# A change to a kernel

A Trainium2 kernel in raw Bass. Each change is traced through the code before it is run; then its result is given, and at the end why.

## The inputs

The reference program's inputs, by name, type and shape:

~~~text
x: float32 [16, 64, 64, 128]
L0_conv_wf0: float32 [128, 128]
L0_conv_uf0: float32 [128, 128]
L0_conv_bf0: float32 [128]
L0_conv_wf1: float32 [128, 128]
L0_conv_uf1: float32 [128, 128]
L0_conv_bf1: float32 [128]
L0_conv_wi: float32 [128, 128]
L0_conv_ui: float32 [128, 128]
L0_conv_bi: float32 [128]
L0_conv_wo: float32 [128, 128]
L0_conv_uo: float32 [128, 128]
L0_conv_bo: float32 [128]
L0_conv_wc: float32 [128, 128]
L0_conv_uc: float32 [128, 128]
L0_conv_bc: float32 [128]
L1_attn_gamma: float32 [128]
L1_attn_beta: float32 [128]
L1_attn_w_qkv: float32 [128, 384]
L1_attn_w_out: float32 [128, 128]
L1_attn_b_out: float32 [128]
L1_attn_conv_w: float32 [8, 1, 33, 1]
L1_ffn_W: float32 [128, 128]
L1_ffn_V: float32 [128, 128]
L1_ffn_gamma: float32 [128]
L1_ffn_beta: float32 [128]
~~~

## The kernel

This version passes the check below. Parts that the changes do not touch are left out, as marked.

~~~python
from contextlib import ExitStack
import concourse.bass as bass
from concourse import mybir
F32 = mybir.dt.float32
BF16 = mybir.dt.bfloat16
ALU = mybir.AluOpType
ACT = mybir.ActivationFunctionType
AX = mybir.AxisListType
P = 128
B = 16
G = 64
C = 128
TOK = G * G
NT = TOK // P
SETS = 2
LANES = B // SETS
CHAINS = 2
# ... lines 18 to 22 left out
STEPS = 192
SLOT = G + 1
# ... lines 25 to 29 left out
    def sb(self, name, shape, dt=F32):
        return self.ctx.enter_context(self.nc.sbuf_tensor(name, shape, dt))
    def ps(self, name, shape, dt=F32):
        return self.ctx.enter_context(self.nc.psum_tensor(name, shape, dt))
    def sem(self, name):
        return self.ctx.enter_context(self.nc.semaphore(name))
def strided(start, dims):
    return bass.AP(tensor=start.tensor, offset=start.offset, ap=[start.ap[0], *dims])
def make_identity(pool, ident, sem):
    pool.memset(ident[:, :], 0.0).then_inc(sem, 1)
# ... lines 40 to 46 stand in the diff
        xin = [m.sb(f"gn_x{s}", [P, NT, C]) for s in range(SETS)]
        D = [m.sb(f"gn_skew{q}", [P, STEPS * G]) for q in range(DB)]
        ident = m.sb("gn_ident", [P, P])
        avg = m.sb("gn_avg", [P, P])
        stats = [m.sb(f"gn_stats{k}", [P, 8, 6]) for k in range(2)]
        mv = m.sb("gn_mv", [P, 2])
        gmean = m.sb("gn_gmean", [P, 1])
        dev = m.sb("gn_dev", [P, 1])
        spread = m.sb("gn_spread", [P, 1])
        veps = m.sb("gn_veps", [P, 1])
        rstd = m.sb("gn_rstd", [P, 1])
        minus_half = m.sb("gn_minus_half", [P, 1])
# ... lines 59 to 74 stand in the diff
            return strided(D[q][:, (PERIOD * s + 4 * k) * G:(PERIOD * s + 4 * k) * G + 1],
                           [[G, 4], [G + 1, G], [G * NT, 2]])
        def image(q, s):
            return strided(D[q][:, PERIOD * s * G:PERIOD * s * G + 1], [[G + 1, G], [G, G]])
        block = ctx.enter_context(nc.Block())
        @block.sync
        def _(sp):
            for k in range(NK):
                lane, s = k // SETS, k % SETS
                if k >= SETS:
                    sp.wait_ge(s_turned, 8 * (k - 1))
                sp.dma_start(xin[s][:, :, :], x[8 * s + lane].rearrange("(p n) c -> p n c", n=NT)).then_inc(s_load[s], 16)
        @block.gpsimd
        def _(pool):
            make_identity(pool, ident, s_const)
            pool.memset(avg[:, :], 1.0 / GN_GROUP).then_inc(s_const, 1)
            pool.wait_ge(s_const, 3)
            v = avg[:, :].rearrange("p (g k) -> p g k", k=GN_GROUP)
            pool.affine_select(out=v, in_=v, compare_op=ALU.is_ge, fill=0.0, base=0,
                               pattern=[[-GN_GROUP, P // GN_GROUP], [0, GN_GROUP]],
                               channel_multiplier=1).then_inc(s_const, 1)
            pool.wait_ge(s_const, 4)
            pool.affine_select(out=v, in_=v, compare_op=ALU.is_ge, fill=0.0, base=GN_GROUP - 1,
                               pattern=[[GN_GROUP, P // GN_GROUP], [0, GN_GROUP]],
                               channel_multiplier=-1).then_inc(s_const, 1)
            pool.memset(minus_half[:, :], -0.5).then_inc(s_const, 1)
            for q in range(1, DB):
                pool.memset(D[q][:, :], 0.0).then_inc(s_const, 1)
            pool.wait_ge(s_const, 6)
            for k in range(NK):
                lane, s = k // SETS, k % SETS
                pool.wait_ge(s_vec, VS * k + 5)
                pool.tensor_tensor(rstd[:, :], veps[:, :], minus_half[:, :], ALU.pow).then_inc(s_pool, 1)
                if s == SETS - 1:
                    pool.wait_ge(s_vec, VS * (k + 1))
                    pool.dma_start(skew[lane], D[lane % DB][:, :]).then_inc(s_store[lane % DB], 16)
            for q in range(DB):
                pool.wait_ge(s_store[q], 16 * len(range(q, LANES, DB)))
        @block.tensor
        def _(pe):
            pe.wait_ge(s_const, 5)
            def mean_of_groups(k):
                pe.wait_ge(s_vec, VS * k + 1)
                nc.tensor.matmul(group[:, 0:1], avg[:, :], mv[:, 0:1], start=True, stop=True).then_inc(s_group, 1)
            def spread_of_groups(k):
                pe.wait_ge(s_vec, VS * k + 4)
                nc.tensor.matmul(group[:, 0:1], avg[:, :], spread[:, :], start=True, stop=True).then_inc(s_group, 1)
            for k in range(NK):
                lane, s = k // SETS, k % SETS
                pe.wait_ge(s_load[s], 16 * (lane + 1))
                for g in range(8):
                    n = 8 * k + g
                    if n >= TB:
                        pe.wait_ge(s_copied, n - TB + 1)
# ... lines 129 to 138 left out
        def _(act):
            for k in range(NK):
                lane, s = k // SETS, k % SETS
                if lane == 0:
                    act.wait_ge(s_clear, 1)
                elif lane < DB:
                    act.wait_ge(s_const, 6 + lane)
                elif s == 0:
                    act.wait_ge(s_store[lane % DB], 16 * (lane // DB))
                for g in range(8):
                    act.wait_ge(s_stats, 8 * k + g + 1)
                    nc.scalar.copy(chunk(lane % DB, s, g), turned[(8 * k + g) % TB][:, :, :].rearrange("c n (i h) -> c n i h", h=2)
                                   ).then_inc(s_copied, 1)
        @block.vector
        def _(dve):
            nc.vector.memset(D[0][:, :], 0.0).then_inc(s_clear, 1)
            def sums(k, g):
                dve.wait_ge(s_turned, 8 * k + g + 1)
                nc.vector.bn_stats(stats[k % 2][:, g, :], turned[(8 * k + g) % TB][:, :, :].rearrange("c n t -> c (n t)")).then_inc(s_stats, 1)
            def centre(k):
                dve.wait_ge(s_group, 2 * k + 1)
                nc.vector.tensor_copy(gmean[:, :], group[:, 0:1]).then_inc(s_vec, 1)
                dve.wait_ge(s_vec, VS * k + 2)
                nc.vector.tensor_tensor(dev[:, :], mv[:, 0:1], gmean[:, :], ALU.subtract).then_inc(s_vec, 1)
                dve.wait_ge(s_vec, VS * k + 3)
                nc.vector.scalar_tensor_tensor(out=spread[:, :], in0=dev[:, :], scalar=dev[:, 0:1], in1=mv[:, 1:2],
                                               op0=ALU.mult, op1=ALU.add).then_inc(s_vec, 1)
            def variance(k):
                dve.wait_ge(s_group, 2 * k + 2)
                nc.vector.tensor_scalar(veps[:, :], group[:, 0:1], EPS, None, ALU.add).then_inc(s_vec, 1)
            def normalise(k):
                lane, s = k // SETS, k % SETS
                dve.wait_ge(s_pool, k + 1)
                nc.vector.scalar_tensor_tensor(out=shift[:, :], in0=gmean[:, :], scalar=-1.0, in1=rstd[:, :],
                                               op0=ALU.mult, op1=ALU.mult).then_inc(s_vec, 1)
                dve.wait_ge(s_vec, VS * k + 6)
                dve.wait_ge(s_copied, 8 * (k + 1))
                nc.vector.tensor_scalar(image(lane % DB, s), image(lane % DB, s), rstd[:, 0:1], shift[:, 0:1],
                                        ALU.mult, ALU.add).then_inc(s_vec, 1)
            for k in range(NK):
# ... lines 179 to 183 left out
                        variance(k - 1)
                    if k and g == 4:
                        normalise(k - 1)
                dve.drain()
                nc.vector.bn_aggr(mv[:, :], stats[k % 2][:, :, :]).then_inc(s_vec, 1)
# ... lines 189 to 194 stand in the diff
    last = min(G, (pair + 1) * 2 * WIN)
    return first, last
def rows_at(t):
    return (min(max(0, (t - PERIOD * (SETS - 1) - G + 1) // GRAIN * GRAIN), G - LEAST_DOWN),
            min(G, max(LEAST_UP, (t // GRAIN + 1) * GRAIN)))
# ... lines 200 to 205 left out
HEADS, DH, LM = 8, 16, 64
SEG = TOK // LM
PAIRS_H = HEADS // 2
GT = 4
# ... lines 210 to 221 left out
def fill_masks(pool, R, sem):
    make_identity(pool, R.ident, sem)
    mask = R.head_mask[:, :, :]
# ... lines 225 to 231 left out
VROW = HEADS * (DH + 1)
QUAD = 32
PIECE = 16 * SLOT
class Lead:
    CONST, SEL, HEAD = 12, 5, 5
    def __init__(self, m, sems):
# ... lines 238 to 242 left out
        self.half = m.sb("a_half", [P, 2, GT])
# ... lines 244 to 250 left out
        self.s_hid_rest = {k: sems.sem(f"a_hid{k}") for k in range(self.HEAD, 8)}
        self.s_xin = [sems.sem(f"a_xin{k}") for k in range(4)]
    def load_hidden(self, sp, hidden, i, piece):
        size = min(PIECE, LSTM_RUN - PIECE * piece)
        sp.dma_start(self.hid[:, PIECE * piece:PIECE * piece + size],
                     hidden[i % LANES, :, bass.ds((i // LANES) * (PERIOD * SLOT) + PIECE * piece, size)]
                     ).then_inc(self.s_hid if piece < self.HEAD else self.s_hid_rest[piece], 16)
# ... lines 258 to 260 left out
    def fill_constants(self, pool, R):
        s = self.s
        fill_masks(pool, R, s["const"])
        pool.memset(self.half[:, :, :], -0.5).then_inc(s["const"], 1)
# ... lines 265 to 275 left out
        pool.wait_ge(s["sel"], self.SEL)
JOINT = (0, 1, PAIRS - 2, PAIRS - 1)
SPLIT0, SPLIT1 = 2 * 2 * WIN, (PAIRS - 2) * 2 * WIN
HALF = G // 2
FIRST = WIN // 2
# ... lines 281 to 287 stand in the diff
    with ExitStack() as ctx:
        m = Memory(nc, ctx)
        hw = [m.sb(f"l_h{q}", [C, LANES, WIN, SLOT]) for q in range(2)]
        w = {n: m.sb("l_" + n, [C, C]) for n in W + U}
        bias = {n: m.sb("l_" + n, [C, 1]) for n in BI}
# ... lines 293 to 302 left out
        lanes = [slice(LPC * c, LPC * c + LPC) for c in range(CHAINS)]
        raw = [[m.ps(f"l_p{n}{k}", [C, 512]) for n in ("f", "c", "io")] for k in range(2)]
        def bank_of(k, g, lanes_in_bank):
            which, half = ((0, 0), (0, 1), (1, 0), (2, 0), (2, 1))[g]
            return raw[k][which][:, :].rearrange("c (a l i) -> c a l i", a=2, l=lanes_in_bank)[:, half]
        banks = [[bank_of(c, g, LPC) for g in range(5)] for c in range(CHAINS)]
        wide = [[bank_of(e, g, LANES) for g in range(5)] for e in range(2)]
# ... lines 310 to 312 left out
        s_clear = sems.sem("l_clear")
        s_x = [[sems.sem(f"l_x{c}{q}") for q in range(2)] for c in range(CHAINS)]
        s_st = [[sems.sem(f"l_store{c}{q}") for q in range(2)] for c in range(CHAINS)]
# ... lines 316 to 321 left out
        def sizes(like, u):
# ... lines 323 to 326 left out
            return slice(r0, r1), slice(r0 + 1, r1 + 1)
        def streamed(t):
            r0, r1 = joint_rows(t)
            r0, r1 = (r0, max(r1, LEAST)) if t < SPLIT0 else (min(r0, G - LEAST), r1)
            return slice(r0, r1), slice(r0 + 1, r1 + 1)
        def folded(rows):
            return slice(rows.start % HALF, rows.start % HALF + rows.stop - rows.start)
        def runs():
            looped = [p for p in range(PAIRS) if rows_of(p) == (0, G)
                      and all(cleared_row(t) == t - G for t in range(2 * WIN * p, 2 * WIN * (p + 1)))]
            lo, hi = looped[0], looped[-1] + 1
            return lo, hi
        LO, HI = runs()
        def each_pair(eng, body, joint):
# ... lines 341 to 363 left out
        def _(sp):
            def load_part(c, k0, k1, sem):
                sp.dma_start(xw[0][:, lanes[c], k0:k1, :].rearrange("c l t g -> c l (t g)"),
                             skew[c * LPC:(c + 1) * LPC, :, k0 * G:k1 * G].rearrange("l c g -> c l g")).then_inc(sem, 16)
            for c in range(CHAINS):
                load_part(c, 0, FIRST, s_w)
            for n in W:
                sp.dma_start(w[n][:, :], weights[n]).then_inc(s_w, 16)
            for c in range(CHAINS):
                load_part(c, FIRST, WIN, s_x[c][0])
            def load(p, q, c):
                sp.dma_start(xw[q][:, lanes[c], :, :].rearrange("c l t g -> c l (t g)"),
                             skew[c * LPC:(c + 1) * LPC, :, bass.ds((2 * p + q) * WIN * G, WIN * G)]
                             .rearrange("l c g -> c l g")).then_inc(s_x[c][q], 16)
# ... lines 378 to 385 left out
            def joint(p):
                for q in range(2):
                    for c in range(CHAINS):
# ... lines 389 to 391 left out
                        elif p:
# ... lines 393 to 396 left out
            sp.dma_start(A.w[:, :], wqkv).then_inc(A.s["w"], 16)
            sp.dma_start(A.gam[:, :], gamma.rearrange("(p a) -> p a", a=1)).then_inc(A.s["w"], 16)
            sp.dma_start(A.bet[:, :], beta.rearrange("(p a) -> p a", a=1)).then_inc(A.s["w"], 16)
            for q in range(2):
                sp.wait_ge(s_st[0][q], 16 * (PAIRS - 2))
            for piece in range(8):
                A.load_hidden(sp, hidden, 0, piece)
            for c in range(3):
# ... lines 405 to 410 stand in the diff
            A.fill_constants(pool, R)
            def store(p, q, c):
                pool.dma_start(hidden[c * LPC:(c + 1) * LPC, :, bass.ds((2 * p + q) * WIN * SLOT, WIN * SLOT)]
                               .rearrange("l c g -> c l g"),
                               hw[q][:, lanes[c], :, :].rearrange("c l t g -> c l (t g)")).then_inc(s_st[c][q], 16)
# ... lines 416 to 428 left out
        def _(pe):
            pe.wait_ge(s_w, 16 * (5 + CHAINS))
            pe.wait_ge(s_u, 16 * 10)
            pe.wait_ge(s_clear, 3)
            def body(p, like):
                for u in range(2 * WIN):
# ... lines 435 to 437 left out
                    for c in range(CHAINS):
                        if k == 0:
                            pe.wait_ge(s_x[c][q], 16 * p + 16)
# ... lines 441 to 452 left out
                        up, left = hprev[:, :, rows], hprev[:, :, slots]
# ... lines 454 to 457 left out
                        nc.tensor.matmul(banks[c][1][:, :, rows], w[U[1]][:, :], left, start=False, stop=True,
# ... lines 459 to 465 left out
            def joint(p):
                for u in range(2 * WIN):
# ... lines 468 to 470 left out
                    at = folded(rows)
                    bank = wide[t % 2]
# ... lines 473 to 487 left out
                    up, left = hprev[:, :, rows], hprev[:, :, slots]
# ... lines 489 to 549 left out
        def _(dve):
# ... lines 551 to 555 left out
            def body(p, like):
                for u in range(2 * WIN):
# ... lines 558 to 560 left out
                    for c in range(CHAINS):
                        at = lanes[c]
                        n, a = cells(c, t), 6 * steps(c, t)
                        up, left, mix, th = keep_up[:, at, rows], keep_left[:, at, rows], fresh[:, at, rows], tanhc[:, at, rows]
# ... lines 565 to 601 left out
            def joint(p):
                for u in range(2 * WIN):
# ... lines 604 to 607 left out
                    up, left, mix = keep_up[:, :, rows], keep_left[:, :, rows], fresh[:, :, rows]
# ... lines 609 to 636 left out
def landmark_phase(nc, sems, R, A, s_st, x, hidden, xnt, tokens, vals):
    with ExitStack() as ctx:
# ... lines 639 to 644 left out
        half, coef, plus, one, m3, sel = A.half, A.coef, A.plus, A.one, A.m3, A.sel
        s_hid, s_hid_rest, s_xin, HEAD = A.s_hid, A.s_hid_rest, A.s_xin, A.HEAD
# ... lines 647 to 673 left out
        L = m.ps("a_l", [P, 512])
# ... lines 675 to 681 left out
        SET, CONST, SEL, CTX = 12, A.CONST, A.SEL, 3
# ... lines 683 to 705 left out
        def before(p, c, k=1):
# ... lines 707 to 801 left out
        def _(pe):
# ... lines 803 to 805 left out
            def turn_hidden(i, c):
# ... lines 807 to 810 left out
                for k in range(GT):
                    mt = nc.tensor.transpose(turn[:, k, :], hrow[c % 2][:, P * k:P * k + P], R.ident[:, :])
                mt.then_inc(s["ht"], 1)
            def turn_normed(i, c):
                wait(pe, "xn", nth(i, c))
                wait(pe, "add", min(nth(i, c) + 1, NG * B))
                for k in range(GT):
                    mt = nc.tensor.transpose(turn[:, k, :], xn[:, k, :], R.ident[:, :])
# ... lines 819 to 823 left out
            def values(i, c):
                wait(pe, "kc", nth(i, c))
                for k in range(GT):
                    mt = nc.tensor.matmul(proj[:, P * k:P * k + P], xnT[c % 4][:, P * k:P * k + P], w[:, 2 * C:3 * C],
# ... lines 828 to 834 left out
            def landmark_scores(i, q):
                wait(pe, "set", SET * i + 4)
                for g in range(PAIRS_H):
                    mt = nc.tensor.matmul(L[:, P + LM * g:P + LM * g + LM], qbd[q][:, P * g:P * g + P], kl[:, :], start=True, stop=True)
# ... lines 839 to 851 left out
            def scores(i, c, q):
# ... lines 853 to 861 left out
                for k in range(GT):
                    at = 512 * c + P * k
# ... lines 864 to 868 left out
            def weigh(i, c, q):
# ... lines 870 to 872 left out
                for k in range(GT):
                    for h in range(2):
                        for g in range(PAIRS_H):
                            at = VROW * (GT * c + k) + (DH + 1) * (2 * g + h)
# ... lines 877 to 992 left out
        def _(dve):
# ... lines 994 to 999 left out
                nc.vector.tensor_tensor(t[c % 2][:, :, :], turn[:, :, :], xin[c % 4][:, :, :], ALU.add).then_inc(s["add"], 1)
# ... lines 1001 to 1009 left out
            def landmark_sums(i, c):
# ... lines 1011 to 1013 left out
                at = slice(512 // SEG * c, 512 // SEG * (c + 1))
# ... lines 1015 to 1039 left out
            def landmark_softmax(i):
# ... lines 1041 to 1045 left out
                nc.vector.tensor_tensor(R.attn2[:, bass.ds(i, 1), :, :].rearrange("p a g l -> p (a g) l"), e2x[:, :, :],
                                        rec2[:, :].unsqueeze(2).broadcast_to([P, PAIRS_H, LM]), ALU.mult).then_inc(s["set"], 1)
# ... lines 1048 to 1051 left out
            def score_shift(i, q):
                wait(dve, "lm", 3 * i + 3)
                nc.vector.tensor_scalar(m3row[q][:, :], L[:, 0:P], -1.0, None, ALU.mult).then_inc(s["set"], 1)
# ... lines 1055 to 1057 left out
            def context(i):
# ... lines 1059 to 1062 left out
                nc.vector.tensor_tensor(R.ctx[:, bass.ds(i, 1), :, :].rearrange("p a g d -> p (a g) d"), split[:, :, 0:DH],
                                        den[:, :].unsqueeze(2).broadcast_to([P, PAIRS_H, DH]), ALU.mult).then_inc(s["ctx"], 1)
# ... lines 1065 to 1095 left out
                    merge_maxima(p - 1)
            each_period(dve, slot)
            keep_context(B - 1)
            context(B - 1)
PINV_ITERS = 6
# ... lines 1101 to 1106 stand in the diff
CONST = 11
class Early:
    def __init__(self, m, sems):
        self.w = m.sb("o_wq", [C, C])
        self.wo = m.sb("o_wo", [C, C])
# ... lines 1112 to 1123 left out
        self.half = m.sb("o_half", [P, GT])
# ... lines 1125 to 1133 left out
    def load_base(self, sp, tokens, b, c):
        sp.dma_start(self.bs[c % 4][:, :, :], tokens[b, 512 * c:512 * c + 512, :].rearrange("(n p) c -> p n c", p=P)
                     ).then_inc(self.s_bl[c % 4], 16)
    def load_v(self, sp, vals, b, half, piece):
        for side in range(2):
            row = 2048 * half + 512 * piece + LM * side
            sp.dma_start(self.v[half][side][:, GT * piece:GT * piece + GT, :],
                         vals[b, row:row + 512, :].rearrange("(n p) c -> p n c", p=P)).then_inc(self.s_v[half], 16)
# ... lines 1142 to 1151 stand in the diff
        cmax = m.sb("i_cmax", [P, NCH])
        top = m.sb("i_top", [P, 2])
        tops = m.sb("i_tops", [P, 2])
        prod = m.sb("i_prod", [P, 1])
        inv = m.sb("i_inv", [P, 1])
        bank = [m.ps(f"i_bank{k}", [P, PCH, LM]) for k in range(4)]
        wide = [[m.ps(f"i_wide{k}{h}", [P, PCH // 2, 2, LM]) for h in range(2)] for k in range(2)]
        s_const = sems.sem("i_const")
        s_norm = sems.sem("i_norm")
        s_col = sems.sem("i_col")
        s_all = sems.sem("i_all")
        zeros = m.sb("i_zeros", [P, HEADS, BAND])
        s_band = sems.sem("i_band")
# ... lines 1165 to 1181 stand in the diff
                sp.dma_start(dst, src).then_inc(E.s["w"], 16)
            sp.dma_start(E.bout[:, :], b_out.rearrange("(a c) -> a c", a=1).broadcast_to([P, C])).then_inc(E.s["w"], 16)
            for c in range(4):
                E.load_tokens(sp, xnt, 0, c)
            sp.wait_ge(s_const, 1)
            sp.dma_start(band.rearrange("h p c -> p h c"), zeros[:, :, :]).then_inc(s_band, 16)
            sp.wait_ge(s_band, 16)
            for h in range(HEADS):
                diagonals = bass.AP(tensor=band.tensor, offset=band.offset + h * P * BAND + EDGE - TAPS // 2,
                                    ap=[[BAND + 1, P], [1, TAPS]])
                sp.dma_start(diagonals, taps[h:h + 1, :].broadcast_to([P, TAPS])).then_inc(s_band, 16)
            for row in (0, EDGE + TOK):
                sp.dma_start(vals[:, row:row + EDGE, :].rearrange("b p c -> p b c"),
# ... lines 1195 to 1205 stand in the diff
            pool.memset(halves[:, :], 0.0).then_inc(s_const, 1)
            pool.wait_ge(s_const, 2)
            for h in HEAD:
                pool.memset(halves[h, h], 1.0).then_inc(s_const, 1)
            pool.wait_ge(s_const, 4)
            for k in range(2):
                pool.memset(E.zb[k][:, :, :], 0.0).then_inc(E.s["const"], 1)
            pool.memset(E.half[:, :], -0.5).then_inc(E.s["const"], 1)
            pool.memset(E.eps[:, :], EPS).then_inc(E.s["const"], 1)
            pool.memset(E.one[:, :], 1.0).then_inc(E.s["const"], 1)
            pool.memset(E.m1[:, :, :], 0.0).then_inc(E.s["const"], 1)
            pool.memset(E.ind[:, :, :], 0.0).then_inc(E.s["const"], 1)
            pool.wait_ge(E.s["const"], 7)
            for k in range(2):
                for h in range(2):
                    ones = DH * (1 - h)
                    pool.memset(E.zb[k][LM * h:LM * h + LM, :, ones:ones + 1], 1.0).then_inc(E.s["const"], 1)
            for g in range(PAIRS_H):
                tile = E.ind[QUAD * g:QUAD * g + QUAD, :, :]
                pool.wait_ge(E.s["const"], CONST)
                if g:
                    pool.wait_ge(E.s["mask"], g)
                pool.affine_select(out=tile, in_=tile, compare_op=ALU.not_equal, fill=1.0, base=0,
                                   pattern=[[-1, 2], [0, LM]], channel_multiplier=1).then_inc(E.s["mask"], 1)
            pool.wait_ge(E.s["mask"], PAIRS_H)
            pool.wait_ge(s_norm, 7)
            pool.partition_all_reduce(tops[:, :], top[:, :], P, RMAX).then_inc(s_all, 1)
# ... lines 1233 to 1238 stand in the diff
            for c in range(NCH):
                if c >= 4:
# ... lines 1241 to 1310 stand in the diff
            steps = 0
            def step(ins):
                nonlocal steps
                steps += 1
                ins.then_inc(s_norm, 1)
                dve.wait_ge(s_norm, steps)
            step(nc.vector.tensor_tensor(eye[1.0][:, :], R.ident[:, 0:LM], R.ident[:, LM:2 * LM], ALU.add))
            for k in (7.0, 15.0, 3.25):
                step(nc.vector.tensor_scalar(eye[k][:, :], eye[1.0][:, :], k, None, ALU.mult))
            step(nc.vector.tensor_reduce(rsum[:, :], x, AX.X, ALU.add))
            step(nc.vector.tensor_reduce(top[:, 0:1], rsum[:, :], AX.X, ALU.max))
            for c in range(NCH):
                dve.wait_ge(s_x, c + 1)
                nc.vector.tensor_reduce(cmax[:, c:c + 1], flat(bank[c % 4][:, :, :]), AX.X, ALU.max).then_inc(s_col, 1)
            dve.wait_ge(s_col, NCH)
            step(nc.vector.tensor_reduce(top[:, 1:2], cmax[:, :], AX.X, ALU.max))
# ... lines 1327 to 1345 stand in the diff
                taken = R.ident[:, DH * (1 - h):P:QUAD]
                nc.vector.tensor_reduce(E.keep[h][:, :], taken, AX.X, ALU.add).then_inc(E.s["keep"], 1)
                dve.wait_ge(E.s["keep"], 2 * h + 1)
                nc.vector.tensor_scalar(E.keep[h][:, :], E.keep[h][:, :], -1.0, 1.0, ALU.mult, ALU.add).then_inc(E.s["keep"], 1)
            dve.wait_ge(s_z, 1)
            for q in range(2):
                nc.vector.tensor_copy(c3[:, 32 * q:32 * q + 32, :].rearrange("p n d -> p (n d)"),
                                      flat(bank[q][:, :, :])).then_inc(s_z, 1)
def output_phase(nc, sems, R, E, xnt, tokens, vals, recips, t2, wx, wx_stats):
    with ExitStack() as ctx:
        m = Memory(nc, ctx)
        w, wo, fw, bout, bands, v, xnT, bs = E.w, E.wo, E.fw, E.bout, E.bands, E.v, E.xnT, E.bs
        kb_lp, pair_mask, zb, keep, ind, m1, half, eps, one = E.kb_lp, E.pair_mask, E.zb, E.keep, E.ind, E.m1, E.half, E.eps, E.one
# ... lines 1359 to 1386 left out
        names = """merge conv convc qm qc ql lp max mt neg s1 exp pv denc pvc rec att ct add wo res
                   loss scaled based bn pow z zt ztc wxm wxc fst stats""".split()
        s = {n: sems.sem("o_" + n) for n in names}
        s.update(E.s)
        s_band, s_v, s_xl, s_bl = E.s_band, E.s_v, E.s_xl, E.s_bl
# ... lines 1392 to 1394 left out
        s_t2 = [sems.sem(f"o_t2st{k}") for k in range(2)]
# ... lines 1396 to 1414 left out
        def at(b, c):
# ... lines 1416 to 1418 left out
        def _(sp):
            def load_tokens(b, c):
                E.load_tokens(sp, xnt, b, c)
            def load_base(b, c):
                E.load_base(sp, tokens, b, c)
            def load_v(b, half, piece):
                E.load_v(sp, vals, b, half, piece)
# ... lines 1426 to 1571 left out
        def _(pe):
# ... lines 1573 to 1587 left out
            def turn_maxima(b, c):
                wait(pe, "max", GT * nth(b, c))
                for k in range(GT):
                    mt = nc.tensor.transpose(bank_l[0][:, P * k:P * k + P], m1[:, k, :], R.ident[:, :])
# ... lines 1592 to 1614 left out
            def convolve(b, c, out):
                half, pair = c // GT, c % GT
# ... lines 1617 to 1625 left out
            def turn_convolved(b, c, q):
                wait(pe, "add", nth(b, c) - 1)
                wait(pe, "wxc", nth(b, c) - 3)
                for k in range(GT):
                    mt = nc.tensor.transpose(bank_y[:, P * k:P * k + P], res[q][:, GT * (c % NG) + k, :], R.ident[:, :])
                mt.then_inc(s["ct"], 1)
            def project(b, c):
                wait(pe, "add", nth(b, c))
                wait(pe, "ztc", nth(b, c) - 2)
                for k in range(GT):
                    mt = nc.tensor.matmul(bank_x[:, k, :], oT[:, P * k:P * k + P], wo[:, :], start=True, stop=True)
                mt.then_inc(s["wo"], 1)
            def turn_normed(b, c):
                wait(pe, "z", nth(b, c))
                wait(pe, "res", min(nth(b, c) + 1, B * NG))
                for k in range(GT):
                    mt = nc.tensor.transpose(bank_x[:, k, :], z[c % 2][:, k, :], R.ident[:, :])
# ... lines 1643 to 1698 left out
        def _(act):
# ... lines 1700 to 1707 left out
            def copy_convolved(b, c, q, bank):
                half, pair = c // GT, c % GT
# ... lines 1710 to 1774 left out
        def _(dve):
# ... lines 1776 to 1798 left out
            def statistics(b, c):
                wait(dve, "wxc", nth(b, c))
                nc.vector.bn_stats(fst[:, c % NG, :], wxs[c % 2][:, :]).then_inc(s["fst"], 1)
                if c % NG == NG - 1:
                    wait(dve, "fst", nth(b, c))
                    at = b - 1 if c < 0 else b
# ... lines 1805 to 1810 left out
                nc.vector.tensor_tensor(oT[:, :], att[c % 2][:, :], bank_y[:, :], ALU.add).then_inc(s["add"], 1)
# ... lines 1812 to 1860 left out
RC = 32
# ... lines 1862 to 1864 left out
PT = RC // PIECES
FILL = 384
ROUNDS = 2
def recurrence_phase(nc, sems, t2, wx, wx_stats, ffn_v_t, gamma, beta, out):
    with ExitStack() as ctx:
# ... lines 1870 to 1876 left out
        half = m.sb("f_half", [C, 1])
        rstd = m.sb("f_rstd", [C, 1])
        scale = m.sb("f_scale", [C, 1])
# ... lines 1880 to 1891 left out
        s_const = sems.sem("f_const")
# ... lines 1893 to 1895 left out
        s_t2 = [sems.sem(f"f_t2{q}") for q in range(2)]
        s_norm = sems.sem("f_norm")
# ... lines 1898 to 1959 left out
        def _(dve):
# ... lines 1961 to 1979 left out
            def add(T, q):
# ... lines 1981 to 1983 left out
                for g in range(GR):
                    dve.wait_ge(s_turn, TURN0 + GR * T + g + 1)
                    at = slice(4 * g, 4 * g + 4)
# ... lines 1987 to 1996 left out
        def _(pe):
# ... lines 1998 to 2000 left out
            def lay(T, q, k, piece):
                if piece == 0 and k == 0:
                    pe.wait_ge(s_norm, T + 1)
                at = slice(RC * k + PT * piece, RC * k + PT * piece + PT)
# ... lines 2005 to 2010 left out
            def turn(T, q, b):
# ... lines 2012 to 2014 left out
                for h in range(P // QUAD):
                    rows = slice(QUAD * h, QUAD * h + QUAD)
                    mt = nc.tensor.matmul(turned[g % 2][rows, b % 4, :], y[q][:, rows, b], ident[:, :], start=True, stop=True)
                if b % 4 == 3:
                    mt.then_inc(s_turn, 1)
            def keep_warm():
                for g in range(P // QUAD):
                    rows = slice(QUAD * g, QUAD * g + QUAD)
                    nc.tensor.matmul(junk[rows, :], idle[:, 0:QUAD], idle[:, :], start=True, stop=True)
            def body(T, q, first, last):
                for u in range(RT):
# ... lines 2026 to 2028 left out
                    for g in range(P // QUAD):
                        rows = slice(QUAD * g, QUAD * g + QUAD)
# ... lines 2031 to 2047 left out
            for piece in range(PIECES):
                lay(0, 0, 0, piece)
# ... lines 2050 to 2061 left out
WEIGHTS = ["wf0", "uf0", "bf0", "wf1", "uf1", "bf1", "wi", "ui", "bi", "wo", "uo", "bo", "wc", "uc", "bc"]
def program(nc, args, out):
    def scratch(name, shape):
        return nc.dram_tensor(name, shape, F32, kind="Internal").ap()
    skew = scratch("skew", (LANES, C, STEPS * G))
    hidden = scratch("hidden", (LANES, C, STEPS * SLOT))
    xnt = scratch("xnt", (B, C, TOK))
    tokens = scratch("tokens", (B, TOK, C))
    vals = scratch("vals", (B, TOK + 2 * EDGE, VROW))
    band = scratch("band", (HEADS, P, BAND))
    recips = scratch("recips", (HEADS, 512))
    t2 = scratch("t2", (B, TOK, C))
    wx = scratch("wx", (B, C, TOK))
    lstm = {n: args["L0_conv_" + n] for n in WEIGHTS}
# ... lines 2076 to 2088 stand in the diff
            output_phase(nc, sems, R, E, xnt, tokens, vals, recips, t2, wx, wx_stats)
        recurrence_phase(nc, sems, t2, wx, wx_stats, args["L1_ffn_V"], args["L1_ffn_gamma"], args["L1_ffn_beta"], out)
def kernel(**inputs):
    import numpy as np
    import concourse.bacc as bacc
    from concourse.bass_utils import run_bass_kernel_spmd
    nc = bacc.Bacc("TRN2", target_bir_lowering=False, num_devices=1)
    arrays, args = {}, {}
    for name, value in inputs.items():
# ... lines 2098 to 2100 left out
        elif name == "L1_attn_conv_w":
            a = a[:, 0, ::-1, 0]
        elif name in ("L1_ffn_W", "L1_ffn_V"):
            a = a.T
        arrays[f"in_{name}"] = np.ascontiguousarray(a)
        args[name] = nc.dram_tensor(f"in_{name}", a.shape, mybir.dt.from_np(a.dtype), kind="ExternalInput").ap()
    out = nc.dram_tensor("out", (B, TOK, C), F32, kind="ExternalOutput").ap()
    program(nc, args, out)
    r = run_bass_kernel_spmd(nc, [arrays], core_ids=[0])
    return np.asarray(r.results[0]["out"]).reshape(B, G, G, C)
~~~

## The check

Each version is built for the chip and then run in the instruction-level simulator with its race detector on. The run must end, and the outputs must be finite and agree with the reference within bounds. A version can fail by a data race, a semaphore race, a deadlock, NaN or inf, wrong values, a read of memory that it has not written, or a refusal by the build. The simulator fills memory that was never written with NaN and refuses most reads of bytes that still belong to an earlier tile.

## Change 1, to the kernel above

~~~diff
--- before.py
+++ after.py
@@ -40,7 +40,7 @@
     pool.wait_ge(sem, 1)
     pool.affine_select(out=ident[:, :], in_=ident[:, :], compare_op=ALU.not_equal, fill=1.0,
                        base=0, pattern=[[-1, P]], channel_multiplier=1).then_inc(sem, 1)
-def group_norm_phase(nc, sems, x, skew):
+def group_norm_phase(nc, x, skew):
     with ExitStack() as ctx:
         m = Memory(nc, ctx)
         TB, DB = 6, 3
@@ -59,16 +59,20 @@
         shift = m.sb("gn_shift", [P, 1])
         turned = [m.ps(f"gn_turned{k}", [P, 4, P]) for k in range(TB)]
         group = m.ps("gn_group", [P, 512])
-        s_const = sems.sem("gn_const")
-        s_clear = sems.sem("gn_clear")
-        s_load = [sems.sem(f"gn_load{s}") for s in range(SETS)]
-        s_turned = sems.sem("gn_turned")
-        s_copied = sems.sem("gn_copied")
-        s_stats = sems.sem("gn_stats")
-        s_vec = sems.sem("gn_vec")
-        s_group = sems.sem("gn_group")
-        s_pool = sems.sem("gn_pool")
-        s_store = [sems.sem(f"gn_store{q}") for q in range(DB)]
+        mine = []
+        def taken(name):
+            mine.append(nc.alloc_semaphore(name=name))
+            return mine[-1]
+        s_const = taken("gn_const")
+        s_clear = taken("gn_clear")
+        s_load = [taken(f"gn_load{s}") for s in range(SETS)]
+        s_turned = taken("gn_turned")
+        s_copied = taken("gn_copied")
+        s_stats = taken("gn_stats")
+        s_vec = taken("gn_vec")
+        s_group = taken("gn_group")
+        s_pool = taken("gn_pool")
+        s_store = [taken(f"gn_store{q}") for q in range(DB)]
         VS = 7
         NK = SETS * LANES
         def chunk(q, s, k):
@@ -189,6 +193,7 @@
             centre(NK - 1)
             variance(NK - 1)
             normalise(NK - 1)
+    return mine
 PAIRS = STEPS // (2 * WIN)
 def rows_of(pair):
     first = max(0, (pair * 2 * WIN - PERIOD * (SETS - 1) - G + 1) // (2 * WIN) * (2 * WIN))
@@ -281,7 +286,7 @@
 LEAST = 12
 def joint_rows(t):
     return (0, t + 1) if t < SPLIT0 else (t - PERIOD * (SETS - 1) - G + 1, G)
-def lstm_phase(nc, sems, R, A, skew, hidden, weights, biases, x, wqkv, gamma, beta):
+def lstm_phase(nc, sems, spent, R, A, skew, hidden, weights, biases, x, wqkv, gamma, beta):
     W = ["wf0", "wf1", "wc", "wi", "wo"]
     U = ["uf0", "uf1", "uc", "ui", "uo"]
     BI = ["bf0", "bf1", "bc", "bi", "bo"]
@@ -405,6 +410,8 @@
                 A.load_x(sp, x, 0, c)
         @block.gpsimd
         def _(pool):
+            for sem in spent:
+                pool.sem_clear(sem)
             pool.memset(zero[:, :], 0.0).then_inc(s_init, 1)
             pool.memset(hw[0][:, :, :, :], 0.0).then_inc(s_init, 1)
             pool.wait_ge(s_init, 2)
@@ -1101,6 +1108,9 @@
 NP = B * PAIRS_H
 PCH = 8
 NCH = NP // PCH
+NQ = NP // 2
+QCH = 8
+NQC = NQ // QCH
 TAPS = 33
 EDGE = 32
 BAND = P + 2 * EDGE
@@ -1142,10 +1152,11 @@
 def pinv_phase(nc, sems, R, E, band, xnt, tokens, vals, taps, wqkv, w_out, b_out, ffn_wT):
     with ExitStack() as ctx:
         m = Memory(nc, ctx)
-        xT = m.sb("i_xT", [P, NP, LM])
-        pz = m.sb("i_pz", [P, NP, 2, LM])
-        tm = m.sb("i_tm", [P, NP, LM])
-        tq = m.sb("i_tq", [P, NP, LM])
+        xT = m.sb("i_xT", [P, 2, NQ, LM])
+        pz = m.sb("i_pz", [P, 2, 2, NQ, LM])
+        other = m.sb("i_other", [P, NQ, LM])
+        tm = m.sb("i_tm", [P, 2, NQ, LM])
+        tq = m.sb("i_tq", [P, 2, NQ, LM])
         eye = {k: m.sb(f"i_eye{n}", [P, LM]) for n, k in enumerate((1.0, 7.0, 15.0, 3.25))}
         halves = m.sb("i_halves", [P, P])
         rsum = m.sb("i_rsum", [P, NP])
@@ -1165,17 +1176,36 @@
         s_x = sems.sem("i_x")
         s_xc = sems.sem("i_xc")
         s_q = sems.sem("i_q")
-        s_t = sems.sem("i_t")
+        s_first = sems.sem("i_first")
+        s_ta = sems.sem("i_ta")
+        s_tb = sems.sem("i_tb")
+        s_t2 = sems.sem("i_t2")
+        s_tq = sems.sem("i_tq")
+        s_moved = sems.sem("i_moved")
         s_pz = sems.sem("i_pz")
         s_new = sems.sem("i_new")
         s_z = sems.sem("i_z")
         block = ctx.enter_context(nc.Block())
         def flat(ap):
             return ap.rearrange("p a l -> p (a l)")
+        def both(k):
+            return eye[k][:, :].unsqueeze(1).broadcast_to([P, QCH, LM])
+        def first_product(eng, k, c, side, sem):
+            if k == 0:
+                eng.wait_ge(s_xc, 2 * NQC + 2 * c + side + 1)
+            else:
+                eng.wait_ge(s_new, 2 * NQC * (k - 1) + 2 * c + 2)
+            eng.tensor_tensor(tm[:, side, quads[c], :], both(7.0), pz[:, 0, side, quads[c], :], ALU.subtract).then_inc(sem, 1)
         x = R.attn2[:, :, :, :].rearrange("p b g l -> p (b g) l")
         c3 = R.ctx[:, :, :, :].rearrange("p b g d -> p (b g) d")
         chunk = [slice(PCH * c, PCH * c + PCH) for c in range(NCH)]
+        quads = [slice(QCH * c, QCH * c + QCH) for c in range(NQC)]
         HEAD = [slice(0, LM), slice(LM, 2 * LM)]
+        TILES = [(r, side) for side in range(2) for r in range(2)]
+        EARLY, LATE = (0, 1), (2, 3)
+        DONE = {(0, 0): 1, (0, 1): 2, (1, 0): 3, (1, 1): 4, (0, 2): 5, (0, 3): 6, (1, 2): 7, (1, 3): 8}
+        def natural(c, side):
+            return x[:, 2 * QCH * c + side:2 * QCH * (c + 1):2, :]
         @block.sync
         def _(sp):
             for dst, src in ((E.w[:, :], wqkv[:, 0:C]), (E.wo[:, :], w_out), (E.fw[:, :], ffn_wT)):
@@ -1195,11 +1225,20 @@
                              zeros[0:EDGE, 0, 0:VROW].unsqueeze(1).broadcast_to([EDGE, B, VROW])).then_inc(s_band, 16)
             sp.wait_ge(s_band, 16 * (HEADS + 3))
             sp.dma_start(E.bands[:, :, :], band[:, :, 2 * EDGE:4 * EDGE].rearrange("h p c -> p h c")).then_inc(E.s_band, 16)
-            for half in range(2):
-                for piece in range(GT):
-                    E.load_v(sp, vals, 0, half, piece)
-            for c in range(4):
-                E.load_base(sp, tokens, 0, c)
+            def move(k, c):
+                if k == 0:
+                    sp.wait_ge(s_xc, 2 * NQC + 2 * c + 2)
+                else:
+                    sp.wait_ge(s_new, 2 * NQC * (k - 1) + 2 * c + 2)
+                for side in range(2):
+                    sp.dma_start(other[HEAD[side], quads[c], :], pz[HEAD[1 - side], 0, side, quads[c], :]).then_inc(s_moved, 16)
+            for k in range(PINV_ITERS):
+                for c in range(NQC):
+                    move(k, c)
+                    if k in (1, 2):
+                        E.load_v(sp, vals, 0, k - 1, c)
+                    elif k == 3:
+                        E.load_base(sp, tokens, 0, c)
         @block.gpsimd
         def _(pool):
             pool.memset(zeros[:, :, :], 0.0).then_inc(s_const, 1)
@@ -1233,6 +1272,15 @@
             pool.wait_ge(s_all, 1)
             pool.tensor_tensor(E.kb_lp[0][:, :, :], R.head_mask[:, :, :], R.k_lm[:, 0:1, :].broadcast_to([C, HEADS, LM]), ALU.mult
                                ).then_inc(E.s["setup"], 1)
+            pool.wait_ge(s_norm, 9)
+            for c in range(NQC):
+                for side in range(2):
+                    pool.tensor_tensor(pz[:, 1, side, quads[c], :], natural(c, side),
+                                       inv[:, :].unsqueeze(2).broadcast_to([P, QCH, LM]), ALU.mult).then_inc(s_first, 1)
+                first_product(pool, 0, c, 1, s_tb)
+            for k in range(1, PINV_ITERS):
+                for c in range(NQC):
+                    first_product(pool, k, c, 1, s_tb)
         @block.tensor
         def _(pe):
             pe.wait_ge(s_const, 4)
@@ -1241,70 +1289,102 @@
                     pe.wait_ge(s_col, c - 3)
                 nc.tensor.matmul(flat(bank[c % 4][:, :, :]), halves[:, :], flat(x[:, chunk[c], :]), start=True, stop=True).then_inc(s_x, 1)
             pe.wait_ge(s_norm, 4)
-            for c in range(NCH):
-                if c < 4:
-                    pe.wait_ge(s_col, NCH + c - 3)
+            for c in range(NQC):
+                if c < 2:
+                    pe.wait_ge(s_col, NCH - 2 + 2 * c)
                 else:
-                    pe.wait_ge(s_xc, c - 3)
-                for j in range(PCH):
-                    for h in HEAD:
-                        mt = nc.tensor.matmul(bank[c % 4][h, j, :], x[h, PCH * c + j, :], eye[1.0][h, :], start=True, stop=True)
+                    pe.wait_ge(s_xc, 2 * (c - 2) + 2)
+                for j in range(QCH):
+                    for r, side in TILES:
+                        mt = nc.tensor.matmul(bank[2 * (c % 2) + r][HEAD[side], j, :], x[HEAD[r], 2 * (QCH * c + j) + side, :],
+                                              eye[1.0][HEAD[r], :], start=True, stop=True)
                 mt.then_inc(s_x, 1)
-            for c in range(NCH):
-                pe.wait_ge(s_xc, NCH + c - 3)
-                for j in range(PCH):
-                    n = PCH * c + j
-                    for h in HEAD:
-                        mt = nc.tensor.matmul(bank[c % 4][h, j, :], xT[h, n, :], xT[h, n, :], start=True, stop=True)
+            for c in range(NQC):
+                pe.wait_ge(s_xc, 2 * (c + 2) + 2)
+                for j in range(QCH):
+                    n = QCH * c + j
+                    for r, side in TILES:
+                        mt = nc.tensor.matmul(bank[2 * (c % 2) + r][HEAD[side], j, :], xT[HEAD[r], side, n, :], xT[HEAD[r], side, n, :],
+                                              start=True, stop=True)
                 mt.then_inc(s_x, 1)
-            pe.wait_ge(s_xc, 2 * NCH)
+            def product(k, c, left, sem):
+                for j in range(QCH):
+                    n = QCH * c + j
+                    for r, side in TILES:
+                        mt = nc.tensor.matmul(bank[2 * (c % 2) + r][HEAD[side], j, :], left(r, side, n), tm[HEAD[r], side, n, :],
+                                              start=True, stop=True)
+                mt.then_inc(sem, 1)
+            def first(k, c):
+                pe.wait_ge(s_ta, NQC * k + c + 1)
+                pe.wait_ge(s_tb, NQC * k + c + 1)
+                if c in LATE:
+                    pe.wait_ge(s_tq, 2 * NQC * k + 2 * (c - 2) + 2)
+                elif k:
+                    pe.wait_ge(s_tq, 2 * NQC * (k - 1) + 2 * (c + 2) + 2)
+                else:
+                    pe.wait_ge(s_xc, 2 * NQC + 2 * (c + 2) + 2)
+                product(k, c, lambda r, side, n: pz[HEAD[r], 0, side, n, :], s_q)
+            def second(k, c):
+                pe.wait_ge(s_t2, 2 * NQC * k + 2 * c + 2)
+                pe.wait_ge(s_moved, 32 * (NQC * k + c + 1))
+                product(k, c, lambda r, side, n: pz[HEAD[r], 0, side, n, :] if r == side else other[HEAD[r], n, :], s_q)
+            def third(k, c):
+                low = 1 if k == PINV_ITERS - 1 else 0
+                pe.wait_ge(s_tq, 2 * NQC * k + 2 * c + 2)
+                if k == 0:
+                    pe.wait_ge(s_first, 2 * c + 2)
+                for part in range(2):
+                    count = 2 * NQC * k + 2 * c + part + 1
+                    if count > 2:
+                        pe.wait_ge(s_new, count - 2)
+                    for j in range(QCH // 2):
+                        n = QCH * c + QCH // 2 * part + j
+                        for r, side in TILES:
+                            mt = nc.tensor.matmul(wide[part][r][HEAD[side], j, low:2, :].rearrange("p a l -> p (a l)"),
+                                                  tq[HEAD[r], side, n, :], pz[HEAD[r], low:2, side, n, :], start=True, stop=True)
+                    mt.then_inc(s_pz, 1)
             for k in range(PINV_ITERS):
-                for stage in range(2):
-                    for c in range(NCH):
-                        at = 3 * NCH * k + NCH * stage
-                        pe.wait_ge(s_t, at + NCH + c - 3 if c >= 4 else at + c + 1 + 4 * stage)
-                        if stage == 0:
-                            pe.wait_ge(s_new, 2 + NCH * k + c + 1)
-                        for j in range(PCH):
-                            n = PCH * c + j
-                            for h in HEAD:
-                                mt = nc.tensor.matmul(bank[c % 4][h, j, :], pz[h, n, 0, :], tm[h, n, :], start=True, stop=True)
-                        mt.then_inc(s_q, 1)
-                first = 1 if k == PINV_ITERS - 1 else 0
-                for c in range(NCH):
-                    pe.wait_ge(s_t, 3 * NCH * k + 2 * NCH + c + 1)
-                    pe.wait_ge(s_new, NCH * (k + 1) + c + 1)
-                    for j in range(PCH):
-                        n = PCH * c + j
-                        for h in HEAD:
-                            mt = nc.tensor.matmul(wide[c % 2][j // 4][h, j % 4, first:2, :].rearrange("p a l -> p (a l)"),
-                                                  tq[h, n, :], pz[h, n, first:2, :].rearrange("p a l -> p (a l)"),
-                                                  start=True, stop=True)
-                    mt.then_inc(s_pz, 1)
-            pe.wait_ge(s_new, 2 + NCH * (PINV_ITERS + 1))
+                for c in EARLY:
+                    first(k, c)
+                if k:
+                    for c in LATE:
+                        third(k - 1, c)
+                for c in EARLY:
+                    second(k, c)
+                for c in LATE:
+                    first(k, c)
+                for c in EARLY:
+                    third(k, c)
+                for c in LATE:
+                    second(k, c)
+            for c in LATE:
+                third(PINV_ITERS - 1, c)
+            pe.wait_ge(s_new, 2 * NQC * PINV_ITERS)
             for n in range(NP):
                 for h in HEAD:
                     out = bank[n // 32][h, n % 32 // 4, DH * (n % 4):DH * (n % 4) + DH]
-                    mt = nc.tensor.matmul(out, pz[h, n, 1, :], c3[h, n, :], start=True, stop=True)
+                    mt = nc.tensor.matmul(out, pz[h, 1, n % 2, n // 2, :], c3[h, n, :], start=True, stop=True)
             mt.then_inc(s_z, 1)
         @block.scalar
         def _(act):
-            act.sem_inc(s_new, 2)
-            for c in range(NCH):
+            for c in range(NQC):
                 act.wait_ge(s_x, NCH + c + 1)
-                nc.scalar.activation(xT[:, chunk[c], :], bank[c % 4][:, :, :], ACT.Identity).then_inc(s_xc, 1)
+                for r in range(2):
+                    nc.scalar.activation(xT[:, r, quads[c], :], bank[2 * (c % 2) + r][:, :, :], ACT.Identity).then_inc(s_xc, 1)
             act.wait_ge(s_norm, 9)
-            for c in range(NCH):
-                act.wait_ge(s_x, 2 * NCH + c + 1)
-                nc.scalar.activation(pz[:, chunk[c], 0, :], bank[c % 4][:, :, :], ACT.Identity, scale=inv[:, 0:1]).then_inc(s_xc, 1)
-                nc.scalar.activation(pz[:, chunk[c], 1, :], x[:, chunk[c], :], ACT.Identity, scale=inv[:, 0:1]).then_inc(s_new, 1)
+            for c in range(NQC):
+                act.wait_ge(s_x, NCH + NQC + c + 1)
+                for r in range(2):
+                    nc.scalar.activation(pz[:, 0, r, quads[c], :], bank[2 * (c % 2) + r][:, :, :], ACT.Identity, scale=inv[:, 0:1]
+                                         ).then_inc(s_xc, 1)
             for k in range(PINV_ITERS):
-                first = 1 if k == PINV_ITERS - 1 else 0
-                for c in range(NCH):
-                    act.wait_ge(s_pz, NCH * k + c + 1)
-                    for h in range(2):
-                        lo = PCH * c + 4 * h
-                        mc = nc.scalar.activation(pz[:, lo:lo + 4, first:2, :], wide[c % 2][h][:, :, first:2, :], ACT.Identity)
+                low = 1 if k == PINV_ITERS - 1 else 0
+                for e in range(2 * NQC):
+                    act.wait_ge(s_pz, 2 * NQC * k + e + 1)
+                    at = slice(QCH // 2 * e, QCH // 2 * (e + 1))
+                    for r in range(2):
+                        mc = nc.scalar.activation(pz[:, low:2, r, at, :],
+                                                  wide[e % 2][r][:, :, low:2, :].rearrange("p j a l -> p a j l"), ACT.Identity)
                     mc.then_inc(s_new, 1)
         @block.vector
         def _(dve):
@@ -1327,19 +1407,30 @@
             dve.wait_ge(s_all, 1)
             step(nc.vector.tensor_tensor(prod[:, :], tops[:, 0:1], tops[:, 1:2], ALU.mult))
             step(nc.vector.reciprocal(inv[:, :], prod[:, :]))
-            def both(k):
-                return eye[k][:, :].unsqueeze(1).broadcast_to([P, PCH, LM])
+            def second_product(k, c):
+                dve.wait_ge(s_q, 2 * NQC * k + DONE[0, c])
+                for r in range(2):
+                    nc.vector.tensor_tensor(tm[:, r, quads[c], :], both(15.0), bank[2 * (c % 2) + r][:, :, :], ALU.subtract
+                                            ).then_inc(s_t2, 1)
+            def last_product(k, c):
+                dve.wait_ge(s_q, 2 * NQC * k + DONE[1, c])
+                for r in range(2):
+                    nc.vector.scalar_tensor_tensor(out=tq[:, r, quads[c], :], in0=bank[2 * (c % 2) + r][:, :, :], scalar=-0.25,
+                                                   in1=both(3.25), op0=ALU.mult, op1=ALU.add).then_inc(s_tq, 1)
+            for c in EARLY:
+                first_product(nc.vector, 0, c, 0, s_ta)
             for k in range(PINV_ITERS):
-                for c in range(NCH):
-                    dve.wait_ge(s_new, 2 + NCH * k + c + 1)
-                    nc.vector.tensor_tensor(tm[:, chunk[c], :], both(7.0), pz[:, chunk[c], 0, :], ALU.subtract).then_inc(s_t, 1)
-                for c in range(NCH):
-                    dve.wait_ge(s_q, 2 * NCH * k + c + 1)
-                    nc.vector.tensor_tensor(tm[:, chunk[c], :], both(15.0), bank[c % 4][:, :, :], ALU.subtract).then_inc(s_t, 1)
-                for c in range(NCH):
-                    dve.wait_ge(s_q, 2 * NCH * k + NCH + c + 1)
-                    nc.vector.scalar_tensor_tensor(out=tq[:, chunk[c], :], in0=bank[c % 4][:, :, :], scalar=-0.25,
-                                                   in1=both(3.25), op0=ALU.mult, op1=ALU.add).then_inc(s_t, 1)
+                for c in EARLY:
+                    second_product(k, c)
+                for c in EARLY:
+                    first_product(nc.vector, k, c + 2, 0, s_ta)
+                    last_product(k, c)
+                for c in LATE:
+                    second_product(k, c)
+                for c in LATE:
+                    if k + 1 < PINV_ITERS:
+                        first_product(nc.vector, k + 1, c - 2, 0, s_ta)
+                    last_product(k, c)
             nc.vector.tensor_reduce(E.pair_mask[:, :, :], R.head_mask[:, :, :].rearrange("c (g a) l -> c a l g", a=2), AX.X, ALU.add
                                     ).then_inc(E.s["pair"], 1)
             for h in range(2):
@@ -2076,13 +2167,15 @@
     attn = {n: args["L1_attn_" + n] for n in ("gamma", "beta", "w_qkv", "w_out", "b_out", "conv_w")}
     with ExitStack() as ctx:
         sems = Memory(nc, ctx)
-        group_norm_phase(nc, sems, args["x"], skew)
+        spent = group_norm_phase(nc, args["x"], skew)
         wx_stats = sems.sb("wx_stats", [C, B, NG * 6])
         with ExitStack() as attention:
             R = Resident(Memory(nc, attention))
             with ExitStack() as landmark:
                 A = Lead(Memory(nc, landmark), sems)
-                s_st = lstm_phase(nc, sems, R, A, skew, hidden, lstm, lstm, args["x"], attn["w_qkv"], attn["gamma"], attn["beta"])
+                s_st = lstm_phase(nc, sems, spent, R, A, skew, hidden, lstm, lstm, args["x"], attn["w_qkv"], attn["gamma"], attn["beta"])
+                for sem in spent:
+                    nc.release_semaphore(sem)
                 landmark_phase(nc, sems, R, A, s_st, args["x"], hidden, xnt, tokens, vals)
             E = Early(Memory(nc, attention), sems)
             pinv_phase(nc, sems, R, E, band, xnt, tokens, vals, attn["conv_w"], attn["w_qkv"], attn["w_out"], attn["b_out"], args["L1_ffn_W"])
~~~

### Trace

1. The diff, in order.
- `group_norm_phase` loses `sems`. Its 13 semaphores come from `nc.alloc_semaphore`, are collected in `mine` and returned.
- `lstm_phase` takes `spent`, and its Pool stream begins with `pool.sem_clear(sem)` for each.
- New constants: NP=64, so NQ=32, QCH=8, NQC=4.
- `xT`, `pz`, `tm`, `tq` are reshaped, and `other` [128, 32, 64] is new.
- `s_t` becomes `s_first, s_ta, s_tb, s_t2, s_tq, s_moved`.
- Helpers `both`, `first_product`, `natural`, `TILES`, `DONE` are added.
- SP gains `move`, with `load_v` and `load_base` spread between the moves.
- Pool gains the `pz[:, 1]` fill and the side-1 `first_product`.
- PE, ACT and DVE loops are rewritten over `bank[0..3]` and `wide[0..1][0..1]`.
- `program` calls `nc.release_semaphore` for each spent semaphore after the LSTM phase.

2. Recycled semaphores: can a clear meet a live wait? The clears stand in the next phase's block. At the end of the norm phase Pool waits for every `s_store[q]` total, and the loads are waited for by PE through `s_load`. Release comes only after `lstm_phase` returns, so no new owner exists while the clears run. The LSTM's own names come from `sems` while the spent ones are still held. What `Block` does at its exit is not printed; nothing in the printed lines makes the clear overlap a wait.

3. Sizes. `xT`, `tm`, `tq` hold 2·32·64·4 = 16384 bytes per partition each, as 64·64·4 did. `pz` stays at 32768. Growth is `other`, 8192 bytes. The total cannot be formed from the printed lines. PSUM is unchanged at eight banks.

4. Layout: do parity and head stay matched? The transpose puts x of head r, pair 2n+side, at partitions `HEAD[side]`, bank offset r, so `xT` has parity on partitions and head as index. The next product reads `xT[HEAD[r], side]` (parity r, head side) and writes partitions `HEAD[side]`, index r: natural again. That matches `natural(c, side)` in `pz[:, 1]`.
`first` flips the layout, so `tm` after `second_product` is flipped. `second` then needs the matrix at natural partition side, index r. For r == side this is `pz[HEAD[r], 0, side]`. For r=0, side=1 it is `pz[HEAD[1], 0, 0]`, which `move` with side=0 copies into `other[HEAD[0]]`. For r=1 it is `pz[HEAD[0], 0, 1]`, in `other[HEAD[1]]`. Both match. `second` returns to natural and `third` flips. Six flips end natural, as `pz[h, 1, n % 2, n // 2, :]` wants.

5. Bank conflicts inside PE. In the transposes and products by quad, row tile r writes `bank[2 * (c % 2) + r]` or `wide[part][r]`, so different row tiles hit different banks there, which is enough under the Trainium skill's PSUM page. The output is 64 partitions × 64 or 128 columns. `third` pairs a 2-D output of 128 columns with a 3-D operand `pz[HEAD[r], low:2, side, n, :]` of 2×64; the counts agree, and whether the builder compares ranks is not printed.

6. Setup counts. Transpose c=0 uses banks 0,1 and waits `s_col` 6 (chunks 4,5 are the last users); c=1 waits 8; c=2 waits `s_xc` 2. The second product at c=0 waits `s_xc` 6, at c=3 waits 12. ACT waits `s_x` 9..12, then 13..16. `s_xc` ends at 16. All agree.

7. Main-loop counts. DVE order gives `s_t2` and `s_tq` two per quad in order 0,1,2,3, so `8k + 2c + 2` is right. `s_ta` runs (0,0),(0,1), then (0,2),(0,3), (1,0)…, matching `4k + c + 1`; Pool's `s_tb` likewise. PE's `s_q` order is first 0,1, second 0,1, first 2,3, second 2,3, which is `DONE`. `s_pz` runs e=0..7 per k, and `wide[e % 2]` reuse waits `s_new` at count−2.
Trip k=1: `first(1,0)` waits `s_ta` 5, whose producer waits `s_new` 2 from `third(0,0)`, issued earlier on PE. It also waits `s_tq` 6, from `last_product(0,2)`, after `second(0,2)`, issued earlier. Last trip: `third(5,3)` waits `s_tq` 48 and the final product `s_new` 48. No cycle is found.

8. Bank and buffer reuse. `first(k,2)` overwrites banks 0,1 after `s_tq` 8k+2, which is `last_product(k,0)`. `first(k,0)` waits for `last_product(k-1,2)`. Rewriting `tm` for k+1 follows `s_new`, hence `third(k,c)`, hence `second(k,c)` on PE. ACT's overwrite of `pz` follows `s_pz` of the same half-quad, and `first`, `second` precede it on PE. Pool's `pz[:, 1]` is covered by `s_first` 2c+2. These close.

9. `other`. A rewrite by `move(k,c)` waits `s_new` 8(k−1)+2c+2, so `second(k-1,c)` has read the old bytes. The read side is `pe.wait_ge(s_moved, 32 * (NQC * k + c + 1))`, and every move raises that one semaphore through two DMAs of 16. Can another move's increments meet the wait?
`move(0,0)` is issued at `s_xc` 10, `move(0,1)` at 12, `move(0,2)` at 14, `move(0,3)` at 16. Those four values come from ACT copies of the second product. Between them SP waits for nothing on `s_moved`, and no gate passes through `second(0,0)`. So up to eight DMAs can be in flight on `s_moved`.

10. What the waits then prove. `second(0,0)` waits 32. Suppose `move(0,0)` has delivered 28 of its 32 while `move(0,1)` has delivered 4: the wait passes with part of `other[:, 0:8, :]` unlanded. The Trainium skill's DMA page says that two DMAs in flight on one semaphore let the later one's early engine completions fill the count, and that completion is not FIFO per issuing engine. On HWDGE an issuing sequencer may even post part of the 16 at once, when fewer than 16 engines are used; here 64 partitions give k=16, so all increments come from engines.
Does another wait in `second` close it? `s_t2` is DVE work on `tm`, independent of the moves. It does not.

11. Later trips. `move(k,c+1)` is gated by `s_new` of (k−1,c+1), again before `second(k,c)` has passed its wait: `third(k-1,1)` precedes `second(k,0)` on PE. So the same overlap repeats. Elsewhere DMA counts are whole: `s_band` waits 16·11 for all of its DMAs, while `s_load` is gated by `s_turned` so only one load per semaphore is open.

12. SP's reordered loads: `E.load_v(sp, vals, 0, k - 1, c)` for k=1,2 gives four pieces for each half, and `load_base` at k=3 gives four, with the same totals as the removed loops. The `s_band` wait still precedes them.

13. Weighing. Layout, counts and bank reuse close. The open fault is `s_moved`: intermediate waits on a semaphore that several unordered DMAs raise, first met at `second(0,0)` in iteration 0. The overlap is structural on every schedule for the ordering, even if the simulated timing happens to deliver values right. It reads as a semaphore race, with the stale read as its consequence. Remaining doubt is whether the detector treats DMAs of one queue as ordered. The forecast is a semaphore race.

Verdict before the run: it fails with a semaphore race (chance of passing: 24 in 100).

### Result

The version failed with a semaphore race.

~~~text
SemaphoreRace: PE (I-35297) waits for semaphore $201 i_moved >= 32, which can be met by SP (I-34753) (incremented it to 16), SP (I-34754) (incremented it to 32) and also by SP (I-34762) (incremented it to 112), SP (I-34763) (incremented it to 128): on hardware the wait may pass after either.
~~~

## Trying a fix

Steps 9 and 10 found this: PE I-35297 is `second(0,0)` waiting for 32; SP I-34753/34754 are `move(0,0)`, and I-34762/34763 (to 112 and 128) are `move(0,3)`. Each quad needs its own semaphore, since all four moves may overlap.

~~~diff
--- before.py
+++ after.py
@@ -1182,5 +1182,5 @@
         s_t2 = sems.sem("i_t2")
         s_tq = sems.sem("i_tq")
-        s_moved = sems.sem("i_moved")
+        s_moved = [sems.sem(f"i_moved{c}") for c in range(NQC)]
         s_pz = sems.sem("i_pz")
         s_new = sems.sem("i_new")
@@ -1232,5 +1232,5 @@
                     sp.wait_ge(s_new, 2 * NQC * (k - 1) + 2 * c + 2)
                 for side in range(2):
-                    sp.dma_start(other[HEAD[side], quads[c], :], pz[HEAD[1 - side], 0, side, quads[c], :]).then_inc(s_moved, 16)
+                    sp.dma_start(other[HEAD[side], quads[c], :], pz[HEAD[1 - side], 0, side, quads[c], :]).then_inc(s_moved[c], 16)
             for k in range(PINV_ITERS):
                 for c in range(NQC):
@@ -1327,5 +1327,5 @@
             def second(k, c):
                 pe.wait_ge(s_t2, 2 * NQC * k + 2 * c + 2)
-                pe.wait_ge(s_moved, 32 * (NQC * k + c + 1))
+                pe.wait_ge(s_moved[c], 32 * (k + 1))
                 product(k, c, lambda r, side, n: pz[HEAD[r], 0, side, n, :] if r == side else other[HEAD[r], n, :], s_q)
             def third(k, c):
~~~

Each wait now counts both DMAs of one quad, 32 per trip. `move(k+1,c)` waits for `s_new` from `third(k,c)`, which PE issues after `second(k,c)`, so its increments follow the wait. Three more semaphores are needed; the 13 released against five added by the change leave a likely margin of eight. A later fault in an unprinted phase, or in reuse of the cleared semaphores, remains possible. Chance of passing: 84 in 100.

The patched version passed the check.

The pass confirms that one semaphore per quad, awaited as `32 * (k + 1)`, removes the reported race and that nothing the check detects lay behind it; the patched version was not run on a chip. It cures the fault and gives up no overlap or part of the change, only three semaphores: the forecast's "margin of eight" is what stands before them, and five remain after, with reuse by left-out phases a guess.

## Why change 1 failed

The rule that decides the case comes from the Trainium skill's page on DMA: DMAs in flight on one semaphore can fill each other's count, so each in-flight slot needs its own. Before the change no such wait existed: both products read `pz[h, n, 0, :]` in place, and neither `other` nor `move` was there. A chip could be harmed: the page reports stale reads from this sharing, and here PE could read `other` before all its bytes have landed.

The trace in hindsight. Steps 9 and 10 decided it, and both hold. Step 10 used `move(0,1)` as its example, while the message names the DMAs of a later move; step 9's eight open DMAs include both. The doubt in step 13, "whether the detector treats DMAs of one queue as ordered", is settled: SP's own DMAs are reported as alternatives. Step 5 left open the builder's check of operand ranks; the build reached the simulator, so they were not refused. The patched version keeps the layout, counts and bank reuse of steps 4 to 8 apart from `s_moved`.

To carry over. When a change adds a stream of DMAs that share one semaphore, check for each wait whether a DMA that it does not count can raise the semaphore before the wait has passed and before the increments that it counts have arrived. If so, give each in-flight slot its own semaphore, or let the wait count every DMA that may be open. DMAs that one wait counts together may share a semaphore, as the two of each quad do in the patch.
